# Two normalised-image buffers instead of one, a reordered prologue that starts the first chunk during weight preparation, and a smaller DMA scratch

A Trainium2 kernel in raw Bass, reviewed for correctness before it was run.

## The reference

~~~python
import numpy as np
import jax
import jax.numpy as jnp
def _softmax(x, axis=-1):
    return jax.nn.softmax(x, axis=axis)
def _gelu(x):
    return jax.nn.gelu(x, approximate=True)
def _silu(x):
    return jax.nn.silu(x)
def _sigmoid(x):
    return jax.nn.sigmoid(x)
def _layernorm(x, axis=-1, eps=1e-5):
    m = jnp.mean(x, axis=axis, keepdims=True)
    v = jnp.var(x, axis=axis, keepdims=True)
    return (x - m) / jnp.sqrt(v + eps)
def _scatter_add(tgt, idx, src, axis=0):
    return tgt.at[idx].add(src)
def _segment_sum(src, seg, n):
    return jax.ops.segment_sum(src, seg, n)
kernel_name = 'mk_conv_preact_d1_conv_nchw64_01a86f'
def setup_inputs(seed: int = 0):
    np.random.seed(seed)
    _w = jnp.asarray
    def _rec_inputs():
        import jax
        import jax.numpy as jnp
        _gk = jax.random.key(seed)
        x = -0.000125 + 0.9999 * jax.random.normal(jax.random.fold_in(_gk, 1), (2048, 64, 16, 16), jnp.float32)
        return x
    x = _rec_inputs()
    def _L0_conv_setup():
        import jax
        import jax.numpy as jnp
        import numpy as np
        DST_R = np.array([1, 1, 2, 3, 4, 4, 6, 7, 8, 10, 11, 12, 14, 14, 15, 16, 17, 17, 16, 15, 14, 14, 12, 10, 8, 6, 4, 4, 3, 2])
        DST_C = np.array([3, 5, 7, 9, 10, 11, 13, 13, 14, 15, 15, 16, 15, 16, 15, 14, 13, 11, 9, 7, 6, 5, 3, 2, 1, 0, 0, 1, 1, 2])
        SRC_R = np.array([13, 13, 14, 15, 16, 16, 6, 7, 8, 10, 11, 12, 2, 2, 3, 4, 5, 5, 4, 3, 2, 2, 12, 10, 8, 6, 16, 16, 15, 14])
        SRC_C = np.array([15, 5, 7, 9, 10, 11, 1, 1, 2, 3, 3, 4, 3, 4, 3, 2, 1, 11, 9, 7, 6, 5, 15, 14, 13, 12, 12, 13, 13, 14])
        _UP = np.zeros((4, 4), np.float32)
        _UP[[0, 0, 1, 2, 2], [0, 1, 1, 1, 2]] = 1
        _LEFT = np.zeros((4, 4), np.float32)
        _LEFT[[1, 2, 2, 2, 3], [1, 0, 1, 2, 1]] = 1
        _RIGHT = np.zeros((4, 4), np.float32)
        _RIGHT[[1, 2, 2, 2, 3], [1, 1, 2, 3, 3]] = 1
        def _out_mask():
            m = np.ones((16, 16), np.float32)
            for i in range(9):
                m[i, 7 + i:16] = 0
            for i in range(7):
                m[9 + i, 0:i + 1] = 0
            m[0, 4:7] = 0
            m[1, 6:8] = 0
            m[2, 8] = 0
            m[3, 9] = 0
            m[6, 12] = 0
            m[7, 13] = 0
            m[8, 14] = 0
            m[9, 14] = 0
            m[10, 14] = 0
            m[11, 15] = 0
            m[13:, 14:] = 0
            m[15, 13] = 0
            m[15, 7:9] = 0
            m[13, 5] = 0
            m[14, 6] = 0
            m[8, 0] = 0
            m[9, 1] = 0
            m[7, 0] = 0
            m[3, 0] = 0
            m[0:3, 0:2] = 0
            m[0, 2] = 0
            return m
        OUT_MASK = _out_mask()
        def _conv(x, w, b):
            y = jax.lax.conv_general_dilated(x, w, window_strides=(2, 2), padding='VALID', dimension_numbers=('NCHW', 'OIHW', 'NCHW'))
            return y + b[None, :, None, None]
        key = jax.random.key(seed)
        ks = jax.random.split(key, 7)
        B, C, O = (2048, 64, 64)
        x = jax.random.normal(ks[0], (B, C, 16, 16), dtype=jnp.float32)
        w_up = jax.random.normal(ks[1], (O, C, 4, 4), dtype=jnp.float32) * 0.05
        b_up = jax.random.normal(ks[2], (O,), dtype=jnp.float32) * 0.05
        w_left = jax.random.normal(ks[3], (O, C, 4, 4), dtype=jnp.float32) * 0.05
        b_left = jax.random.normal(ks[4], (O,), dtype=jnp.float32) * 0.05
        w_right = jax.random.normal(ks[5], (O, C, 4, 4), dtype=jnp.float32) * 0.05
        b_right = jax.random.normal(ks[6], (O,), dtype=jnp.float32) * 0.05
        return {'x': x, 'w_up': w_up, 'b_up': b_up, 'w_left': w_left, 'b_left': b_left, 'w_right': w_right, 'b_right': b_right}
    _L0_conv_all = _L0_conv_setup()
    _L0_conv_in = {k: v for k, v in _L0_conv_all.items() if k in ('w_up', 'b_up', 'w_left', 'b_left', 'w_right', 'b_right', )}
    del _L0_conv_all
    return {
        "x": x,
        "L0_conv_w_up": _L0_conv_in["w_up"],
        "L0_conv_b_up": _L0_conv_in["b_up"],
        "L0_conv_w_left": _L0_conv_in["w_left"],
        "L0_conv_b_left": _L0_conv_in["b_left"],
        "L0_conv_w_right": _L0_conv_in["w_right"],
        "L0_conv_b_right": _L0_conv_in["b_right"],
    }
def reference(x, L0_conv_w_up, L0_conv_b_up, L0_conv_w_left, L0_conv_b_left, L0_conv_w_right, L0_conv_b_right):
    import jax
    import jax.numpy as jnp
    def _L0_conv_ref(x, w_up, b_up, w_left, b_left, w_right, b_right):
        import jax
        import jax.numpy as jnp
        import numpy as np
        DST_R = np.array([1, 1, 2, 3, 4, 4, 6, 7, 8, 10, 11, 12, 14, 14, 15, 16, 17, 17, 16, 15, 14, 14, 12, 10, 8, 6, 4, 4, 3, 2])
        DST_C = np.array([3, 5, 7, 9, 10, 11, 13, 13, 14, 15, 15, 16, 15, 16, 15, 14, 13, 11, 9, 7, 6, 5, 3, 2, 1, 0, 0, 1, 1, 2])
        SRC_R = np.array([13, 13, 14, 15, 16, 16, 6, 7, 8, 10, 11, 12, 2, 2, 3, 4, 5, 5, 4, 3, 2, 2, 12, 10, 8, 6, 16, 16, 15, 14])
        SRC_C = np.array([15, 5, 7, 9, 10, 11, 1, 1, 2, 3, 3, 4, 3, 4, 3, 2, 1, 11, 9, 7, 6, 5, 15, 14, 13, 12, 12, 13, 13, 14])
        _UP = np.zeros((4, 4), np.float32)
        _UP[[0, 0, 1, 2, 2], [0, 1, 1, 1, 2]] = 1
        _LEFT = np.zeros((4, 4), np.float32)
        _LEFT[[1, 2, 2, 2, 3], [1, 0, 1, 2, 1]] = 1
        _RIGHT = np.zeros((4, 4), np.float32)
        _RIGHT[[1, 2, 2, 2, 3], [1, 1, 2, 3, 3]] = 1
        def _out_mask():
            m = np.ones((16, 16), np.float32)
            for i in range(9):
                m[i, 7 + i:16] = 0
            for i in range(7):
                m[9 + i, 0:i + 1] = 0
            m[0, 4:7] = 0
            m[1, 6:8] = 0
            m[2, 8] = 0
            m[3, 9] = 0
            m[6, 12] = 0
            m[7, 13] = 0
            m[8, 14] = 0
            m[9, 14] = 0
            m[10, 14] = 0
            m[11, 15] = 0
            m[13:, 14:] = 0
            m[15, 13] = 0
            m[15, 7:9] = 0
            m[13, 5] = 0
            m[14, 6] = 0
            m[8, 0] = 0
            m[9, 1] = 0
            m[7, 0] = 0
            m[3, 0] = 0
            m[0:3, 0:2] = 0
            m[0, 2] = 0
            return m
        OUT_MASK = _out_mask()
        def _conv(x, w, b):
            y = jax.lax.conv_general_dilated(x, w, window_strides=(2, 2), padding='VALID', dimension_numbers=('NCHW', 'OIHW', 'NCHW'))
            return y + b[None, :, None, None]
        xp = jnp.pad(x, ((0, 0), (0, 0), (1, 1), (1, 1)))
        xp = xp.at[:, :, DST_R, DST_C].set(xp[:, :, SRC_R, SRC_C])
        up = _conv(xp, w_up * jnp.asarray(_UP), b_up)
        left = _conv(xp, w_left * jnp.asarray(_LEFT), b_left)
        right = _conv(xp, w_right * jnp.asarray(_RIGHT), b_right)
        B, O = (up.shape[0], up.shape[1])
        out = jnp.zeros((B, O, 16, 16), x.dtype)
        out = out.at[:, :, 0::2, 0::2].set(up)
        out = out.at[:, :, 1::2, 0::2].set(left)
        out = out.at[:, :, 1::2, 1::2].set(right)
        return out * jnp.asarray(OUT_MASK)
    def _gn(v, G=32, eps=1e-5):
        B_, C_, H_, W_ = v.shape
        g = v.reshape(B_, G, C_ // G, H_, W_)
        m = jnp.mean(g, axis=(2, 3, 4), keepdims=True)
        s = jnp.var(g, axis=(2, 3, 4), keepdims=True)
        return ((g - m) / jnp.sqrt(s + eps)).reshape(v.shape)
    def _ln_c(v, eps=1e-6):
        m = jnp.mean(v, axis=1, keepdims=True)
        s = jnp.var(v, axis=1, keepdims=True)
        return (v - m) / jnp.sqrt(s + eps)
    def _ln_t(v, eps=1e-5):
        m = jnp.mean(v, axis=-1, keepdims=True)
        s = jnp.var(v, axis=-1, keepdims=True)
        return (v - m) / jnp.sqrt(s + eps)
    def _to_tokens(v):
        B_, C_, H_, W_ = v.shape
        return v.reshape(B_, C_, H_ * W_).transpose(0, 2, 1)
    def _from_tokens(t, like):
        B_, C_, H_, W_ = like.shape
        return t.transpose(0, 2, 1).reshape(B_, C_, H_, W_)
    x = x + _L0_conv_ref(_gn(x), L0_conv_w_up, L0_conv_b_up, L0_conv_w_left, L0_conv_b_left, L0_conv_w_right, L0_conv_b_right)
    return x
_drawn_inputs = setup_inputs
def setup_inputs(seed=0):
    import zlib
    import numpy as np
    out = dict(_drawn_inputs(seed))
    spreads = {}
    factors = {'L0_conv_b_up': 3.672, 'L0_conv_b_left': 3.646, 'L0_conv_b_right': 3.064}
    for name, (base, spread) in spreads.items():
        noise = np.random.default_rng([zlib.crc32(name.encode()), seed]).standard_normal(out[name].shape)
        drawn = base * np.exp(spread * noise) if base else spread * noise
        out[name] = jnp.asarray(drawn.astype(out[name].dtype))
    for name, factor in factors.items():
        out[name] = (out[name] * factor).astype(out[name].dtype)
    return out
~~~

## The kernel before

This version passed the check below.

~~~python
from contextlib import ExitStack
import concourse.bass as bass
import numpy as np
from concourse import mybir
F32 = mybir.dt.float32
F16 = mybir.dt.float16
I32 = mybir.dt.int32
ALU = mybir.AluOpType
ACT = mybir.ActivationFunctionType
AX = mybir.AxisListType
P = 128
B, C, HW = 2048, 64, 16
PIX = HW * HW
G = 16
NCHUNK = B // (2 * G)
SLOTS = 8
ROUNDS = NCHUNK // SLOTS
LAG = 2
GD = 8
EPS = 1e-5
GROUP = 2 * PIX
X_SCALE = 2048.0
W_SCALE = 512.0
TP = 18
T_PAIR = 17 * TP
H_PAIR = 8 * 27 + 9
def t_at(r, c):
    return TP * (r - 1) + c
def h_at(r, c):
    return 27 * (r // 2) - 18 + c if r % 2 == 0 else 27 * (r // 2) + (c - 1) // 2
UP, LEFT, RIGHT = range(3)
TAPS = [
    [(0, 0), (0, 1), (1, 1), (2, 1), (2, 2)],
    [(1, 1), (2, 0), (2, 1), (2, 2), (3, 1)],
    [(1, 1), (2, 1), (2, 2), (2, 3), (3, 3)],
]
OUT_AT = [(0, 0), (1, 0), (1, 1)]
NT = 5
NTAP = 3 * NT
NPART = 2 * NTAP
BANKS = [
    [(UP, 2, 0, 3, 2, 1, 6, (6,)), (UP, 3, 0, 2, 2, 1, 6, (6,))],
    [(LEFT, 2, 0, 2, 2, 1, 6, (6,)), (LEFT, 3, 1, 2, 2, 1, 6, (6,)), (LEFT, 1, 1, 2, 5, 2, 4, (4,))],
    [(RIGHT, 2, 0, 2, 2, 1, 7, (6, 7)), (RIGHT, 3, 0, 2, 2, 1, 6, (6,)), (RIGHT, 0, 1, 2, 7, 3, 2, (2,))],
    [(UP, 1, 1, 2, 6, 3, 3, (3,)), (LEFT, 0, 1, 2, 7, 4, 2, (2,)), (RIGHT, 1, 0, 2, 5, 3, 4, (4,))],
]
NB = len(BANKS)
BANK_COLS = [sum(r[3] * r[6] for r in rects) * G for rects in BANKS]
BANK_AT = [sum(BANK_COLS[:j]) for j in range(NB)]
PIECES = [
    (4, -1, 6, 2, 1, 14), (3, -1, 4, 4, 2, 8), (5, 1, 3, 4, 2, 7),
    (2, 2, 2, 14, 7, 6), (1, 3, 2, 16, 8, 2), (10, 16, 1, 2, 1, 1),
]
WRAPS = [
    (t_at(1, 3), t_at(13, 15), [(13 * TP + 13, -11 * TP - 11, 2), (TP - 1, TP - 1, 4)]),
    (t_at(1, 5), t_at(13, 5), [(13 * TP, -11 * TP, 2), (TP + 2, TP + 2, 4)]),
    (t_at(6, 0), t_at(6, 12), [(13, -11, 2), (2 * TP + 1, 2 * TP + 1, 4)]),
    (t_at(4, 1), t_at(16, 13), [(10 * TP + 5, -14 * TP - 7, 2), (9, -3, 2)]),
    (t_at(7, 13), t_at(7, 1), [(4 * TP + 2, 4 * TP + 2, 2)]),
]
PREP_BANKS = 8
STAT_OPS = 11
def starts(k):
    return isinstance(k, int) and k == 0
def view(tensor, at, dims, first=0, parts=P):
    full = tensor[:, ]
    row = full.ap[0][0]
    return bass.AP(full.tensor, full.offset + first * row + at, [[row, parts]] + [list(d) for d in dims])
def hex_conv(nc, x, w_up, b_up, w_left, b_left, w_right, b_right, out):
    ctx = ExitStack()
    with ctx:
        def sb(name, shape, dt):
            return ctx.enter_context(nc.sbuf_tensor(name, shape, dt))
        def sem(name):
            return ctx.enter_context(nc.semaphore(name))
        x_dram = x.rearrange("(n g h) c r q -> n (h c) g (r q)", g=G, h=2)
        out_dram = out.rearrange("(n g h) c r q -> n (h c) g (r q)", g=G, h=2)
        xs = sb("xs", [P, SLOTS, G * PIX], F32)
        tn = sb("tn", [P, G * T_PAIR], F32)
        hi = [sb(f"hi{b}", [P, G * H_PAIR], F16) for b in range(2)]
        lo = [sb(f"lo{b}", [P, G * H_PAIR], F16) for b in range(2)]
        wts = sb("wts", [P, NPART, P], F16)
        res = sb("res", [P, sum(BANK_COLS)], F32)
        ident = sb("ident", [P, P], F16)
        bias = sb("bias", [P, 3], F32)
        stats = sb("stats", [P, G, 12], F32)
        msum = sb("msum", [P, G], F32)
        dev = sb("dev", [P, G, 4], F32)
        vsum = sb("vsum", [P, G], F32)
        var = sb("var", [P, G], F32)
        std = sb("std", [P, G], F32)
        small = sb("small", [P, 4, G], F32)
        rstd = sb("rstd", [P, G], F32)
        nmr = sb("nmr", [P, G], F32)
        wmax = sb("wmax", [P, 6], F32)
        psum = [ctx.enter_context(nc.psum_tensor(f"bank{j}", [P, 512], F32)) for j in range(2 * NB)]
        raw = xs[:, SLOTS - 1, 0:3 * C * 16]
        raw_v = raw.rearrange("p (t c k) -> p t c k", t=3, k=16)
        used = xs[:, SLOTS - 2, 0:NTAP * C]
        used_v = used.rearrange("p (n c) -> p n c", n=NTAP)
        blocks = xs[:, SLOTS - 2, NTAP * C:3 * NTAP * C].bitcast(F16)
        blocks_v = blocks.rearrange("p (n c) -> p n c", n=NPART)
        loaded = [sem(f"loaded{s}") for s in range(SLOTS)]
        stored = [sem(f"stored{s}") for s in range(SLOTS)]
        w_loaded = sem("w_loaded")
        cleared = sem("cleared")
        taps_used = sem("taps_used")
        w_step = sem("w_step")
        w_scaled = sem("w_scaled")
        w_high = sem("w_high")
        w_low = sem("w_low")
        bn_done = sem("bn_done")
        stat_step = sem("stat_step")
        var_ready = sem("var_ready")
        std_ready = sem("std_ready")
        norm_ready = sem("norm_ready")
        t_dve = sem("t_dve")
        t_act = sem("t_act")
        t_ready = sem("t_ready")
        hi_ready = sem("hi_ready")
        lo_ready = sem("lo_ready")
        bank_full = sem("bank_full")
        bank_empty = sem("bank_empty")
        bank_added = sem("bank_added")
        def t_image(g):
            return view(tn, g * T_PAIR + t_at(2, 1), [(TP, 15), (1, HW)])
        def x_image(s, g):
            return xs[:, s, g * PIX + HW:(g + 1) * PIX].rearrange("p (r q) -> p r q", q=HW)
        def t_piece(piece):
            r, c, rows, dr, dc, w = piece
            return view(tn, t_at(r, c), [(T_PAIR, G), (dr * TP + dc, rows), (1 + r % 2, w)])
        def h_piece(part, piece):
            r, c, rows, dr, dc, w = piece
            step = 27 * (dr // 2) + (dc if r % 2 == 0 else dc // 2)
            return view(part, h_at(r, c), [(H_PAIR, G), (step, rows), (1, w)])
        block = ctx.enter_context(nc.Block())
        @block.sync
        def _(sp):
            def load(i, s):
                sp.dma_start(xs[:, s, :].rearrange("p (g q) -> p g q", g=G),
                             x_dram[SLOTS * i + s]).then_inc(loaded[s], 16)
            def store(i, s):
                sp.wait_ge(bank_added, NB * (SLOTS * i + s + 1))
                sp.dma_start(out_dram[SLOTS * i + s],
                             xs[:, s, :].rearrange("p (g q) -> p g q", g=G)).then_inc(stored[s], 16)
            load(0, 0)
            for t, w in enumerate((w_up, w_left, w_right)):
                for h in range(2):
                    sp.dma_start(raw[C * h:C * h + C, t * C * 16:(t + 1) * C * 16],
                                 w.rearrange("o c a b -> o (c a b)")).then_inc(w_loaded, 16)
            for t, b in enumerate((b_up, b_left, b_right)):
                for h in range(2):
                    sp.dma_start(bias[C * h:C * h + C, t:t + 1],
                                 b.rearrange("(o a) -> o a", a=1)).then_inc(w_loaded, 16)
            for s in range(1, SLOTS - 2):
                load(0, s)
            sp.wait_ge(bank_empty, PREP_BANKS)
            load(0, SLOTS - 2)
            def step(i, s, more=True):
                store(i, s)
                if s:
                    if more:
                        sp.wait_ge(stored[s - 1], 16 * (i + 1))
                        load(i + 1, s - 1)
                else:
                    if not starts(i):
                        sp.wait_ge(stored[SLOTS - 1], 16 * i)
                    load(i, SLOTS - 1)
            for s in range(SLOTS):
                step(0, s)
            with sp.Fori(1, ROUNDS - 1) as i:
                for s in range(SLOTS):
                    step(i, s)
            for s in range(SLOTS):
                step(ROUNDS - 1, s, more=False)
            for s in range(SLOTS):
                sp.wait_ge(stored[s], 16 * ROUNDS)
        @block.vector
        def _(dve):
            def bn(i, s, g0, g1):
                if g0 == 0:
                    dve.wait_ge(loaded[s], 16 * (i + 1))
                for g in range(g0, g1):
                    last = nc.vector.bn_stats(stats[:, g, 0:6], xs[:, s, g * PIX:(g + 1) * PIX])
                if g1 == G:
                    last.then_inc(bn_done, 1)
            def moments(k):
                done = STAT_OPS * k
                means = stats[:, :, 1:11:3]
                m2s = stats[:, :, 2:12:3]
                nc.vector.stream_shuffle(stats[:, :, 6:12], stats[:, :, 0:6],
                                         [p ^ 1 for p in range(32)]).then_inc(stat_step, 1)
                dve.wait_ge(stat_step, done + 1)
                nc.vector.reduce_sum(msum[:], means, axis=AX.X).then_inc(stat_step, 1)
                dve.wait_ge(stat_step, done + 2)
                nc.vector.scalar_tensor_tensor(dev[:], msum[:].unsqueeze(2).to_broadcast([P, G, 4]), -0.25, means,
                                               op0=ALU.mult, op1=ALU.add).then_inc(stat_step, 1)
                dve.wait_ge(stat_step, done + 3)
                nc.vector.tensor_tensor(dev[:], dev[:], dev[:], ALU.mult).then_inc(stat_step, 1)
                dve.wait_ge(stat_step, done + 4)
                nc.vector.scalar_tensor_tensor(dev[:], dev[:], float(PIX // 2), m2s,
                                               op0=ALU.mult, op1=ALU.add).then_inc(stat_step, 1)
                dve.wait_ge(stat_step, done + 5)
                nc.vector.reduce_sum(vsum[:], dev[:], axis=AX.X).then_inc(stat_step, 1)
                dve.wait_ge(stat_step, done + 6)
                nc.vector.tensor_scalar(var[:], vsum[:], 1.0 / GROUP, EPS,
                                        ALU.mult, ALU.add).then_inc(var_ready, 1)
            def norms(k):
                done = STAT_OPS * k + 6
                dve.wait_ge(std_ready, k + 1)
                nc.vector.reciprocal(small[:, 0], std[:]).then_inc(stat_step, 1)
                dve.wait_ge(stat_step, done + 1)
                nc.vector.tensor_tensor(small[:, 1], small[:, 0], small[:, 0], ALU.mult).then_inc(stat_step, 1)
                dve.wait_ge(stat_step, done + 2)
                nc.vector.tensor_tensor(small[:, 2], small[:, 1], var[:], ALU.mult).then_inc(stat_step, 1)
                dve.wait_ge(stat_step, done + 3)
                nc.vector.tensor_scalar(small[:, 3], small[:, 2], -0.5 * X_SCALE, 1.5 * X_SCALE,
                                        ALU.mult, ALU.add).then_inc(stat_step, 1)
                dve.wait_ge(stat_step, done + 4)
                nc.vector.tensor_tensor(rstd[:], small[:, 3], small[:, 0], ALU.mult).then_inc(stat_step, 1)
                dve.wait_ge(stat_step, done + 5)
                nc.vector.scalar_tensor_tensor(nmr[:], msum[:], -0.25, rstd[:],
                                               op0=ALU.mult, op1=ALU.mult).then_inc(norm_ready, 1)
            def normalise(k, s):
                dve.wait_ge(norm_ready, k + 1)
                if starts(k):
                    dve.wait_ge(cleared, 2)
                else:
                    dve.wait_ge(lo_ready, k)
                for g in range(GD):
                    last = nc.vector.tensor_scalar(t_image(g), x_image(s, g), rstd[:, g:g + 1], nmr[:, g:g + 1],
                                                   ALU.mult, ALU.add)
                last.then_inc(t_dve, 1)
            def wrap(k, more):
                dve.wait_ge(t_dve, k + 1)
                dve.wait_ge(t_act, k + 1)
                for n, (dst, src, dims) in enumerate(WRAPS):
                    if more and n == len(WRAPS) - 1:
                        dve.wait_ge(bn_done, k + 2)
                    last = nc.vector.tensor_copy(view(tn, dst, [(T_PAIR, G)] + [(d, n) for d, _, n in dims]),
                                                 view(tn, src, [(T_PAIR, G)] + [(d, n) for _, d, n in dims]))
                last.then_inc(t_ready, 1)
            def step(i, s, more=True):
                k = SLOTS * i + s
                ahead = (i, s + 1) if s < SLOTS - 1 else (i + 1, 0)
                moments(k)
                if more:
                    bn(*ahead, 0, G // 2)
                norms(k)
                normalise(k, s)
                if more:
                    bn(*ahead, G // 2, G)
                wrap(k, more)
            bn(0, 0, 0, G)
            dve.wait_ge(bn_done, 1)
            dve.wait_ge(taps_used, 1)
            nc.vector.reduce_max(wmax[:, 0:1], used, axis=AX.X, apply_absolute_value=True).then_inc(w_step, 1)
            dve.wait_ge(w_step, 1)
            nc.vector.tensor_scalar(wmax[:, 1:2], wmax[:, 0:1], 1e-30, None, ALU.max).then_inc(w_step, 1)
            dve.wait_ge(w_step, 2)
            nc.vector.tensor_scalar(wmax[:, 2:3].bitcast(I32), wmax[:, 1:2].bitcast(I32), 0x7F800000, None,
                                    ALU.bitwise_and).then_inc(w_step, 1)
            dve.wait_ge(w_step, 3)
            nc.vector.reciprocal(wmax[:, 3:4], wmax[:, 2:3]).then_inc(w_step, 1)
            nc.vector.tensor_scalar(wmax[:, 5:6], wmax[:, 2:3], 1.0 / (W_SCALE * X_SCALE), None,
                                    ALU.mult).then_inc(w_step, 1)
            dve.wait_ge(w_step, 4)
            nc.vector.tensor_scalar(wmax[:, 4:5], wmax[:, 3:4], W_SCALE, None, ALU.mult).then_inc(w_step, 1)
            dve.wait_ge(w_step, 6)
            nc.vector.tensor_scalar(used, used, wmax[:, 4:5], None, ALU.mult).then_inc(w_scaled, 1)
            for s in range(SLOTS):
                step(0, s)
            with dve.Fori(1, ROUNDS - 1) as i:
                for s in range(SLOTS):
                    step(i, s)
            for s in range(SLOTS):
                step(ROUNDS - 1, s, more=s < SLOTS - 1)
        @block.scalar
        def _(act):
            def root(k):
                act.wait_ge(var_ready, k + 1)
                nc.scalar.activation(std[:], var[:], ACT.Sqrt).then_inc(std_ready, 1)
            def normalise(k, s, g0, g1):
                if g0 == GD:
                    act.wait_ge(norm_ready, k + 1)
                    if starts(k):
                        act.wait_ge(cleared, 2)
                    else:
                        act.wait_ge(lo_ready, k)
                for g in range(g0, g1):
                    last = nc.scalar.activation(t_image(g), x_image(s, g), ACT.Identity,
                                                bias=nmr[:, g:g + 1], scale=rstd[:, g:g + 1])
                if g1 == G:
                    last.then_inc(t_act, 1)
            def high(k, b):
                act.wait_ge(t_ready, k + 1)
                act.wait_ge(bank_full, PREP_BANKS + NB * (k - 1))
                for piece in PIECES:
                    last = nc.scalar.copy(h_piece(hi[b], piece), t_piece(piece))
                last.then_inc(hi_ready, 1)
            def evacuate(k, b, j):
                act.wait_ge(bank_full, PREP_BANKS + NB * k + j + 1)
                if not starts(k):
                    act.wait_ge(bank_added, NB * (k - 1) + j + 1)
                at = 0
                for n, rect in enumerate(BANKS[j]):
                    cols = rect[3] * rect[6] * G
                    if n and rect[0] == BANKS[j][n - 1][0]:
                        continue
                    cols = sum(q[3] * q[6] * G for q in BANKS[j][n:] if q[0] == rect[0])
                    last = nc.scalar.activation(res[:, BANK_AT[j] + at:BANK_AT[j] + at + cols],
                                                psum[NB * b + j][:, at:at + cols], ACT.Identity,
                                                bias=bias[:, rect[0]:rect[0] + 1], scale=wmax[:, 5:6])
                    at += cols
                last.then_inc(bank_empty, 1)
            def step(i, s, old=True):
                k = SLOTS * i + s
                root(k)
                if old:
                    evacuate(k - LAG, s % 2, 0)
                    evacuate(k - LAG, s % 2, 1)
                normalise(k, s, GD, GD + 4)
                if old:
                    evacuate(k - LAG, s % 2, 2)
                    evacuate(k - LAG, s % 2, 3)
                normalise(k, s, GD + 4, G)
                high(k, s % 2)
            act.wait_ge(w_loaded, 16 * 12)
            for t in range(3):
                for n, (a, b) in enumerate(TAPS[t]):
                    last = nc.scalar.copy(used_v[:, t * NT + n], raw_v[:, t, :, 4 * a + b])
            last.then_inc(taps_used, 1)
            act.wait_ge(w_scaled, 1)
            act.wait_ge(cleared, 1)
            for h in range(2):
                rows = slice(C * h, C * h + C)
                last = nc.scalar.copy(blocks_v[rows, 0:NTAP, rows], used_v[rows])
            last.then_inc(w_high, 1)
            for j in range(PREP_BANKS):
                n = min(4, NPART - 4 * j)
                act.wait_ge(bank_full, j + 1)
                nc.scalar.copy(wts[:, 4 * j:4 * j + n, :].rearrange("p n o -> p (n o)"),
                               psum[j][:, 0:n * P]).then_inc(bank_empty, 1)
            for s in range(SLOTS):
                step(0, s, old=s >= LAG)
            with act.Fori(1, ROUNDS) as i:
                for s in range(SLOTS):
                    step(i, s)
            for k in range(NCHUNK - LAG, NCHUNK):
                for j in range(NB):
                    evacuate(k, k % 2, j)
        @block.gpsimd
        def _(pool):
            nc.gpsimd.memset(blocks.bitcast(F32), 0.0)
            nc.gpsimd.memset(ident[:], 0.0).then_inc(cleared, 1)
            pool.wait_ge(cleared, 1)
            nc.gpsimd.affine_select(out=ident[:], in_=ident[:], compare_op=ALU.not_equal, fill=1.0,
                                    base=0, pattern=[[-1, P]], channel_multiplier=1)
            for part in (*hi, *lo):
                nc.gpsimd.memset(part[:].bitcast(F32), 0.0)
            nc.gpsimd.memset(tn[:], 0.0).then_inc(cleared, 1)
            pool.wait_ge(cleared, 2)
            pool.wait_ge(w_high, 1)
            for h in range(2):
                rows = slice(C * h, C * h + C)
                nc.gpsimd.tensor_tensor(blocks_v[rows, NTAP:NPART, rows], used_v[rows],
                                        blocks_v[rows, 0:NTAP, rows], ALU.subtract).then_inc(w_low, 1)
                pool.wait_ge(w_low, h + 1)
            def low(k, b):
                pool.wait_ge(hi_ready, k + 1)
                for piece in PIECES:
                    last = nc.gpsimd.tensor_tensor(h_piece(lo[b], piece), t_piece(piece),
                                                   h_piece(hi[b], piece), ALU.subtract)
                last.then_inc(lo_ready, 1)
            def add(k, s, j):
                pool.wait_ge(bank_empty, PREP_BANKS + NB * k + j + 1)
                at = BANK_AT[j]
                for t, r0, c0, rows, dr, dc, w, kept in BANKS[j]:
                    x0 = s * G * PIX + HW * (2 * r0 + OUT_AT[t][0]) + 2 * c0 + OUT_AT[t][1]
                    xstep = 2 * HW * dr + 2 * dc
                    pieces = [(0, rows, 0, kept[0])]
                    if kept[-1] > kept[0]:
                        pieces.append((rows - 1, 1, kept[0], kept[-1] - kept[0]))
                    for row, nrow, col, width in pieces:
                        onto = view(xs, x0 + row * xstep + 2 * col, [(PIX, G), (xstep, nrow), (2, width)])
                        last = nc.gpsimd.tensor_tensor(
                            onto, view(res, at + row * w + col, [(rows * w, G), (w, nrow), (1, width)]),
                            onto, ALU.add)
                    at += rows * w * G
                last.then_inc(bank_added, 1)
            def step(i, s, old=True):
                k = SLOTS * i + s
                if old:
                    for j in range(NB):
                        add(k - LAG, (s - LAG) % SLOTS, j)
                low(k, s % 2)
            for s in range(SLOTS):
                step(0, s, old=s >= LAG)
            with pool.Fori(1, ROUNDS) as i:
                for s in range(SLOTS):
                    step(i, s)
            for k in range(NCHUNK - LAG, NCHUNK):
                for j in range(NB):
                    add(k, k % SLOTS, j)
        @block.tensor
        def _(pe):
            pe.wait_ge(w_low, 2)
            pe.wait_ge(cleared, 2)
            for j in range(PREP_BANKS):
                for n in range(4 * j, min(4 * j + 4, NPART)):
                    last = nc.tensor.matmul(psum[j][:, (n - 4 * j) * P:(n - 4 * j + 1) * P], blocks_v[:, n, :],
                                            ident[:], start=True, stop=True)
                last.then_inc(bank_full, 1)
            pe.wait_ge(bank_empty, PREP_BANKS)
            def taps(part, rect, tap):
                t, r0, c0, rows, dr, dc, w, _ = rect
                r, c = 2 * r0 + tap[0], 2 * c0 + tap[1]
                odd = r % 2
                step = 27 * dr + (dc if odd else 2 * dc)
                return view(part, h_at(r, c), [(H_PAIR, G), (step, rows), (1 if odd else 2, w)])
            def convolve(k, b):
                pe.wait_ge(lo_ready, k + 1)
                for j, rects in enumerate(BANKS):
                    pe.wait_ge(bank_empty, NB * k + j + 1)
                    at = 0
                    for q, rect in enumerate(rects):
                        cols = rect[3] * rect[6] * G
                        for n, tap in enumerate(TAPS[rect[0]]):
                            for m, (wpart, xpart) in enumerate(((0, hi[b]), (0, lo[b]), (1, hi[b]))):
                                last = nc.tensor.matmul(
                                    psum[NB * b + j][:, at:at + cols], wts[:, wpart * NTAP + NT * rect[0] + n, :],
                                    taps(xpart, rect, tap), start=(q == 0 and n == 0 and m == 0),
                                    stop=(n == NT - 1 and m == 2), skip_group_check=True)
                        at += cols
                    last.then_inc(bank_full, 1)
            with pe.Fori(0, NCHUNK // 2) as i:
                for b in range(2):
                    convolve(2 * i + b, b)
_INS = ["x", "L0_conv_w_up", "L0_conv_b_up", "L0_conv_w_left", "L0_conv_b_left", "L0_conv_w_right", "L0_conv_b_right"]
def kernel(**inputs):
    import concourse.bacc as _bacc
    from concourse.bass_utils import run_bass_kernel_spmd as _run
    nc = _bacc.Bacc("TRN2", target_bir_lowering=False, num_devices=1)
    arrays, args = {}, []
    for name in _INS:
        a = np.ascontiguousarray(inputs[name])
        arrays[f"in_{name}"] = a
        args.append(nc.dram_tensor(f"in_{name}", a.shape, mybir.dt.from_np(a.dtype), kind="ExternalInput").ap())
    shape = arrays["in_x"].shape
    out = nc.dram_tensor("out_0", shape, F32, kind="ExternalOutput").ap()
    hex_conv(nc, *args, out)
    r = _run(nc, [arrays], core_ids=[0])
    return r.results[0]["out_0"]
~~~

## The change

The padded normalised image `tn` is double-buffered by chunk parity, so the normalisation of one chunk no longer waits for the low part of the high/low split of the chunk before it. The prologue is rearranged so that chunk 0's statistics, normalisation, wrap and high part overlap the weight scaling and transposes. Zero fills are shared between the Vector and Pool engines, and the low weight part moves from Pool to Vector. The DMA scratch is cut to 4096 bytes to make room for the second image buffer.

~~~diff
--- before.py
+++ after.py
@@ -75,9 +75,9 @@
             return ctx.enter_context(nc.semaphore(name))
         x_dram = x.rearrange("(n g h) c r q -> n (h c) g (r q)", g=G, h=2)
         out_dram = out.rearrange("(n g h) c r q -> n (h c) g (r q)", g=G, h=2)
         xs = sb("xs", [P, SLOTS, G * PIX], F32)
-        tn = sb("tn", [P, G * T_PAIR], F32)
+        tn = [sb(f"tn{b}", [P, G * T_PAIR], F32) for b in range(2)]
         hi = [sb(f"hi{b}", [P, G * H_PAIR], F16) for b in range(2)]
         lo = [sb(f"lo{b}", [P, G * H_PAIR], F16) for b in range(2)]
         wts = sb("wts", [P, NPART, P], F16)
         res = sb("res", [P, sum(BANK_COLS)], F32)
@@ -102,8 +102,9 @@
         blocks_v = blocks.rearrange("p (n c) -> p n c", n=NPART)
         loaded = [sem(f"loaded{s}") for s in range(SLOTS)]
         stored = [sem(f"stored{s}") for s in range(SLOTS)]
         w_loaded = sem("w_loaded")
+        t_cleared = sem("t_cleared")
         cleared = sem("cleared")
         taps_used = sem("taps_used")
         w_step = sem("w_step")
         w_scaled = sem("w_scaled")
@@ -121,15 +122,22 @@
         lo_ready = sem("lo_ready")
         bank_full = sem("bank_full")
         bank_empty = sem("bank_empty")
         bank_added = sem("bank_added")
-        def t_image(g):
-            return view(tn, g * T_PAIR + t_at(2, 1), [(TP, 15), (1, HW)])
+        def t_image(b, g):
+            return view(tn[b], g * T_PAIR + t_at(2, 1), [(TP, 15), (1, HW)])
+        def wait_t_free(engine, k):
+            if starts(k):
+                engine.wait_ge(t_cleared, 1)
+            elif starts(k - 1):
+                engine.wait_ge(cleared, 3)
+            else:
+                engine.wait_ge(lo_ready, k - 1)
         def x_image(s, g):
             return xs[:, s, g * PIX + HW:(g + 1) * PIX].rearrange("p (r q) -> p r q", q=HW)
-        def t_piece(piece):
+        def t_piece(b, piece):
             r, c, rows, dr, dc, w = piece
-            return view(tn, t_at(r, c), [(T_PAIR, G), (dr * TP + dc, rows), (1 + r % 2, w)])
+            return view(tn[b], t_at(r, c), [(T_PAIR, G), (dr * TP + dc, rows), (1 + r % 2, w)])
         def h_piece(part, piece):
             r, c, rows, dr, dc, w = piece
             step = 27 * (dr // 2) + (dc if r % 2 == 0 else dc // 2)
             return view(part, h_at(r, c), [(H_PAIR, G), (step, rows), (1, w)])
@@ -222,24 +230,21 @@
                 nc.vector.scalar_tensor_tensor(nmr[:], msum[:], -0.25, rstd[:],
                                                op0=ALU.mult, op1=ALU.mult).then_inc(norm_ready, 1)
             def normalise(k, s):
                 dve.wait_ge(norm_ready, k + 1)
-                if starts(k):
-                    dve.wait_ge(cleared, 2)
-                else:
-                    dve.wait_ge(lo_ready, k)
+                wait_t_free(dve, k)
                 for g in range(GD):
-                    last = nc.vector.tensor_scalar(t_image(g), x_image(s, g), rstd[:, g:g + 1], nmr[:, g:g + 1],
+                    last = nc.vector.tensor_scalar(t_image(s % 2, g), x_image(s, g), rstd[:, g:g + 1], nmr[:, g:g + 1],
                                                    ALU.mult, ALU.add)
                 last.then_inc(t_dve, 1)
-            def wrap(k, more):
+            def wrap(k, b, more):
                 dve.wait_ge(t_dve, k + 1)
                 dve.wait_ge(t_act, k + 1)
                 for n, (dst, src, dims) in enumerate(WRAPS):
                     if more and n == len(WRAPS) - 1:
                         dve.wait_ge(bn_done, k + 2)
-                    last = nc.vector.tensor_copy(view(tn, dst, [(T_PAIR, G)] + [(d, n) for d, _, n in dims]),
-                                                 view(tn, src, [(T_PAIR, G)] + [(d, n) for _, d, n in dims]))
+                    last = nc.vector.tensor_copy(view(tn[b], dst, [(T_PAIR, G)] + [(d, n) for d, _, n in dims]),
+                                                 view(tn[b], src, [(T_PAIR, G)] + [(d, n) for _, d, n in dims]))
                 last.then_inc(t_ready, 1)
             def step(i, s, more=True):
                 k = SLOTS * i + s
                 ahead = (i, s + 1) if s < SLOTS - 1 else (i + 1, 0)
@@ -249,13 +254,17 @@
                 norms(k)
                 normalise(k, s)
                 if more:
                     bn(*ahead, G // 2, G)
-                wrap(k, more)
+                wrap(k, s % 2, more)
+            nc.vector.memset(tn[0][:], 0.0).then_inc(t_cleared, 1)
             bn(0, 0, 0, G)
             dve.wait_ge(bn_done, 1)
+            moments(0)
             dve.wait_ge(taps_used, 1)
             nc.vector.reduce_max(wmax[:, 0:1], used, axis=AX.X, apply_absolute_value=True).then_inc(w_step, 1)
+            norms(0)
+            normalise(0, 0)
             dve.wait_ge(w_step, 1)
             nc.vector.tensor_scalar(wmax[:, 1:2], wmax[:, 0:1], 1e-30, None, ALU.max).then_inc(w_step, 1)
             dve.wait_ge(w_step, 2)
             nc.vector.tensor_scalar(wmax[:, 2:3].bitcast(I32), wmax[:, 1:2].bitcast(I32), 0x7F800000, None,
@@ -263,13 +272,21 @@
             dve.wait_ge(w_step, 3)
             nc.vector.reciprocal(wmax[:, 3:4], wmax[:, 2:3]).then_inc(w_step, 1)
             nc.vector.tensor_scalar(wmax[:, 5:6], wmax[:, 2:3], 1.0 / (W_SCALE * X_SCALE), None,
                                     ALU.mult).then_inc(w_step, 1)
-            dve.wait_ge(w_step, 4)
+            dve.wait_ge(w_step, 5)
             nc.vector.tensor_scalar(wmax[:, 4:5], wmax[:, 3:4], W_SCALE, None, ALU.mult).then_inc(w_step, 1)
             dve.wait_ge(w_step, 6)
             nc.vector.tensor_scalar(used, used, wmax[:, 4:5], None, ALU.mult).then_inc(w_scaled, 1)
-            for s in range(SLOTS):
+            bn(0, 1, 0, G)
+            wrap(0, 0, True)
+            dve.wait_ge(w_high, 1)
+            for h in range(2):
+                rows = slice(C * h, C * h + C)
+                last = nc.vector.tensor_tensor(blocks_v[rows, NTAP:NPART, rows], used_v[rows],
+                                               blocks_v[rows, 0:NTAP, rows], ALU.subtract)
+            last.then_inc(w_low, 1)
+            for s in range(1, SLOTS):
                 step(0, s)
             with dve.Fori(1, ROUNDS - 1) as i:
                 for s in range(SLOTS):
                     step(i, s)
@@ -282,22 +299,19 @@
                 nc.scalar.activation(std[:], var[:], ACT.Sqrt).then_inc(std_ready, 1)
             def normalise(k, s, g0, g1):
                 if g0 == GD:
                     act.wait_ge(norm_ready, k + 1)
-                    if starts(k):
-                        act.wait_ge(cleared, 2)
-                    else:
-                        act.wait_ge(lo_ready, k)
+                    wait_t_free(act, k)
                 for g in range(g0, g1):
-                    last = nc.scalar.activation(t_image(g), x_image(s, g), ACT.Identity,
+                    last = nc.scalar.activation(t_image(s % 2, g), x_image(s, g), ACT.Identity,
                                                 bias=nmr[:, g:g + 1], scale=rstd[:, g:g + 1])
                 if g1 == G:
                     last.then_inc(t_act, 1)
             def high(k, b):
                 act.wait_ge(t_ready, k + 1)
                 act.wait_ge(bank_full, PREP_BANKS + NB * (k - 1))
                 for piece in PIECES:
-                    last = nc.scalar.copy(h_piece(hi[b], piece), t_piece(piece))
+                    last = nc.scalar.copy(h_piece(hi[b], piece), t_piece(b, piece))
                 last.then_inc(hi_ready, 1)
             def evacuate(k, b, j):
                 act.wait_ge(bank_full, PREP_BANKS + NB * k + j + 1)
                 if not starts(k):
@@ -329,20 +343,24 @@
             for t in range(3):
                 for n, (a, b) in enumerate(TAPS[t]):
                     last = nc.scalar.copy(used_v[:, t * NT + n], raw_v[:, t, :, 4 * a + b])
             last.then_inc(taps_used, 1)
+            root(0)
+            normalise(0, 0, GD, G)
             act.wait_ge(w_scaled, 1)
             act.wait_ge(cleared, 1)
             for h in range(2):
                 rows = slice(C * h, C * h + C)
                 last = nc.scalar.copy(blocks_v[rows, 0:NTAP, rows], used_v[rows])
             last.then_inc(w_high, 1)
+            act.wait_ge(cleared, 2)
+            high(0, 0)
             for j in range(PREP_BANKS):
                 n = min(4, NPART - 4 * j)
                 act.wait_ge(bank_full, j + 1)
                 nc.scalar.copy(wts[:, 4 * j:4 * j + n, :].rearrange("p n o -> p (n o)"),
                                psum[j][:, 0:n * P]).then_inc(bank_empty, 1)
-            for s in range(SLOTS):
+            for s in range(1, SLOTS):
                 step(0, s, old=s >= LAG)
             with act.Fori(1, ROUNDS) as i:
                 for s in range(SLOTS):
                     step(i, s)
@@ -350,27 +368,22 @@
                 for j in range(NB):
                     evacuate(k, k % 2, j)
         @block.gpsimd
         def _(pool):
-            nc.gpsimd.memset(blocks.bitcast(F32), 0.0)
-            nc.gpsimd.memset(ident[:], 0.0).then_inc(cleared, 1)
+            nc.gpsimd.memset(ident[:], 0.0)
+            nc.gpsimd.memset(blocks.bitcast(F32), 0.0).then_inc(cleared, 1)
             pool.wait_ge(cleared, 1)
             nc.gpsimd.affine_select(out=ident[:], in_=ident[:], compare_op=ALU.not_equal, fill=1.0,
                                     base=0, pattern=[[-1, P]], channel_multiplier=1)
-            for part in (*hi, *lo):
-                nc.gpsimd.memset(part[:].bitcast(F32), 0.0)
-            nc.gpsimd.memset(tn[:], 0.0).then_inc(cleared, 1)
-            pool.wait_ge(cleared, 2)
-            pool.wait_ge(w_high, 1)
-            for h in range(2):
-                rows = slice(C * h, C * h + C)
-                nc.gpsimd.tensor_tensor(blocks_v[rows, NTAP:NPART, rows], used_v[rows],
-                                        blocks_v[rows, 0:NTAP, rows], ALU.subtract).then_inc(w_low, 1)
-                pool.wait_ge(w_low, h + 1)
+            nc.gpsimd.memset(hi[0][:].bitcast(F32), 0.0)
+            nc.gpsimd.memset(lo[0][:].bitcast(F32), 0.0).then_inc(cleared, 1)
+            nc.gpsimd.memset(tn[1][:], 0.0)
+            nc.gpsimd.memset(hi[1][:].bitcast(F32), 0.0)
+            nc.gpsimd.memset(lo[1][:].bitcast(F32), 0.0).then_inc(cleared, 1)
             def low(k, b):
                 pool.wait_ge(hi_ready, k + 1)
                 for piece in PIECES:
-                    last = nc.gpsimd.tensor_tensor(h_piece(lo[b], piece), t_piece(piece),
+                    last = nc.gpsimd.tensor_tensor(h_piece(lo[b], piece), t_piece(b, piece),
                                                    h_piece(hi[b], piece), ALU.subtract)
                 last.then_inc(lo_ready, 1)
             def add(k, s, j):
                 pool.wait_ge(bank_empty, PREP_BANKS + NB * k + j + 1)
@@ -403,9 +416,9 @@
                 for j in range(NB):
                     add(k, k % SLOTS, j)
         @block.tensor
         def _(pe):
-            pe.wait_ge(w_low, 2)
+            pe.wait_ge(w_low, 1)
             pe.wait_ge(cleared, 2)
             for j in range(PREP_BANKS):
                 for n in range(4 * j, min(4 * j + 4, NPART)):
                     last = nc.tensor.matmul(psum[j][:, (n - 4 * j) * P:(n - 4 * j + 1) * P], blocks_v[:, n, :],
@@ -439,9 +452,10 @@
 _INS = ["x", "L0_conv_w_up", "L0_conv_b_up", "L0_conv_w_left", "L0_conv_b_left", "L0_conv_w_right", "L0_conv_b_right"]
 def kernel(**inputs):
     import concourse.bacc as _bacc
     from concourse.bass_utils import run_bass_kernel_spmd as _run
-    nc = _bacc.Bacc("TRN2", target_bir_lowering=False, num_devices=1)
+    nc = _bacc.Bacc("TRN2", target_bir_lowering=False, num_devices=1,
+                     dynamic_dma_scratch_size=4096)
     arrays, args = {}, []
     for name in _INS:
         a = np.ascontiguousarray(inputs[name])
         arrays[f"in_{name}"] = a
~~~

## The check

The check is the build for the chip, then a run in the instruction-level simulator with its race detector on. The run must end, and the outputs must be finite and agree with the reference within bounds. The ways it can end:

A. it passes
B. a data race: two accesses to the same memory (SBUF, PSUM or DRAM) that nothing orders, a PSUM bank conflict among them
C. a semaphore race: a wait that different increments can meet, or an increment or clear that is not ordered with a wait and can change what the wait sees
D. deadlock or hang: instructions wait on each other for ever, whether the build finds the cycle, the simulator stops, or the run times out
E. NaN or inf turns up in an output or on the way
F. wrong values: finite, but they differ from the reference by more than the check allows
G. a read of memory that was never written or still holds another tile's data, or an access out of bounds
H. the build refuses the kernel: no space, an operand or instruction that the hardware rules do not allow, or a check of the builder such as low-precision accumulation
I. the chip stops the program with an error

## The review, before the run

**SBUF space.** Per partition:
- `xs` takes 131072 bytes and two `tn` take 39168.
- `hi` and `lo` together take 28800, `wts` 7680 and `res` 7040.
- The small tensors take about 2 KB, for a total near 215.7 KB.

The Trainium skill's SBUF page gives 224 KiB active and about 208 KiB (212992) usable with the 16 KiB scratch, so the second `tn` would not fit by default. With `dynamic_dma_scratch_size=4096` the limit should be about 220 KiB, which fits. Every DMA is issued from `sync`, and the skill's DMA page places descriptor rings in SBUF only for the GpSimd path, so the smaller scratch starves nothing. This keyword deserves the least trust, because no line of the kernel shows how the builder treats it.

**`tn[b]` reuse.** Chunk k writes `tn[k % 2]`; `s % 2` equals that parity because SLOTS is 8. The last readers are `high(k-2)` and `low(k-2)`. `low(k-2)` raises `lo_ready` to k-1, and both writers wait `engine.wait_ge(lo_ready, k - 1)`. `wrap` runs later on Vector, so it is covered. Inside `Fori`, k is an expression of at least 8, so the last branch is the right one.

**First use of each image.** `tn[0]` is zeroed by Vector, and both writers wait `t_cleared` 1. `tn[1]` is zeroed by Pool before the third `cleared` increment, and k=1 waits `cleared` 3. All borders are therefore initialised.

**`hi`/`lo` zero fills.** `hi[0]` and `lo[0]` precede `cleared` 2, which Scalar awaits before `high(0, 0)`. `hi[1]` and `lo[1]` precede `cleared` 3, which Scalar awaits in `normalise(1, ...)` before `high(1, 1)`. Pool's `low` follows through `hi_ready`, and PE follows through `lo_ready`.

**Looser coupling.** `rstd` and `nmr` are rewritten by `norms(k+1)` only after `wrap(k)` waited `t_dve` and `t_act` at k+1. `hi[b]` is still guarded by `bank_full` 8+4(k-1), the end of `convolve(k-2)`. `xs`, `res` and PSUM keep their former chains.

**Prologue deadlock.**
- Vector raises `var_ready`, waits `taps_used`, then waits `std_ready`. Scalar supplies both in that order, needing only the weight loads and `var_ready`.
- Vector then supplies `norm_ready` and `w_scaled`. Scalar consumes them and raises `t_act` and `w_high`.
- `wrap(0, 0, True)` needs `t_act` 1, not `w_high`, so `t_ready` cannot be stuck behind it.
- `high(0, 0)` waits `bank_full` at 8-4=4 before Scalar has evacuated any preparation bank. PE fills all eight preparation banks without waiting on `bank_empty`. It needs only `w_low` 1 and `cleared` 2, and `w_high` has already released Vector to raise `w_low`. There is no cycle.

**Counts.** `moments(0)` gives six `stat_step` increments and `norms(0)` five, so step 1 starts at 11. `bn(0, 0)` and `bn(0, 1)` give `bn_done` 2, which `wrap(0)` awaits before `moments(1)`. `w_step` reaches 5 before the new wait for 5, and 6 before `used` is scaled. `w_low` is now raised once, and PE waits for 1. Each chunk-0 call appears once, and both `range(1, SLOTS)` loops skip it. Pool still starts at step 0.

**Weight staging in slot 6.** The Pool memset reaches Scalar through `cleared` 1, Vector through `w_high`, and PE through `w_low`. The slot-6 load waits `bank_empty` 8, after every reader. The `ident` fill comes before the memset that raises `cleared` 1, and the select comes before `cleared` 2.

**Stats.** `bn(0, 1)` overwrites columns 0:6 after `moments(0)` has waited `stat_step` 5, so all readers are done.

**Operands.** The moved subtract has both inputs on the same 64 partitions and writes F16 from fp32 arithmetic. It accumulates nothing, and its two halves touch disjoint partitions. Vector completes in order, so the increment on the second covers the first, as in `normalise`.

**PSUM.** Scalar reads bank j only after `bank_full` j+1, while PE moves to other banks.

**Numerics.** Scales and the order of sums are unchanged.

Chances: A 89%, B 3%, C 1%, D 2%, E 0.5%, F 1%, G 0.5%, H 2.5%, I 0.5%.

Forecast: A

## The result

The version passed the check.

## Why

The version passed build, simulation and race detector. No variant with a part left out was run, so the slips below are reasoned from the code.

**Reuse of `tn[b]`.** Chunk k writes `tn[k % 2]`, last read by `high(k-2)` on Scalar and `low(k-2)` on Pool. Pool's `low(k-2)` waits for `hi_ready` k-1, so it follows that `high`. Its own increment brings `lo_ready` to k-1. Both writers wait for exactly that in `engine.wait_ge(lo_ready, k - 1)`. A wait for k-2 would have let Vector's normalisation overwrite an image that Pool still reads.

**First use.** `tn[0]` is cleared by Vector and guarded by `t_cleared`; `tn[1]` is cleared by Pool and guarded by `engine.wait_ge(cleared, 3)`. Waiting for `cleared` 2 there would have left Pool's fill of `tn[1]` unordered with the first writes of chunk 1. For chunk 0, `act.wait_ge(cleared, 2)` stands before `high(0, 0)` and does the same for `hi[0]`.

**Prologue order.** Scalar's code has the `blocks_v` copies with `w_high`, then `high(0, 0)`, then the evacuation of the preparation banks. `high(0, 0)` waits for `bank_full` 8 + 4·(0-1) = 4. Those increments come from PE, which needs `w_low`; Vector raises `w_low` after `dve.wait_ge(w_high, 1)`. Since `w_high` is raised earlier in Scalar's code, the chain closes. With `high(0, 0)` placed above the copies, Scalar would have waited on `bank_full` while holding back the `w_high` that leads to it. PE fills all eight preparation banks without a wait on `bank_empty`, so Scalar's delay cannot block it.

**Counters.** The prologue runs chunk 0 once: six `stat_step` increments from `moments(0)` and five from `norms(0)` make 11, the base that chunk 1 uses. `bn(0, 1, 0, G)` brings `bn_done` to 2, which `wrap(0, 0, True)` awaits. Vector's and Scalar's loops start at `range(1, SLOTS)`; a loop from 0 would have run chunk 0 again and moved the counts that its steps raise. `w_low` is raised once and `pe.wait_ge(w_low, 1)` matches it. One Vector increment covers both halves of the subtract, since it follows the second of two instructions completing in order.

**Steady state.** The new wait asks for one fewer `lo_ready` than before, and Pool's `low(k-2)` stands two steps ahead of the chunk that needs it. The weaker wait adds no cycle. Vector's `wrap` still waits for `t_dve` and `t_act`, so `rstd` and `nmr` cannot be rewritten while Scalar reads them.

**Space.** The named buffers add to 215716 bytes per partition. That is over the about 208 KiB of the default and within about 220 KiB, the budget once 4096 bytes of scratch replace 16384. The accepted build shows that the allocation fits with `dynamic_dma_scratch_size=4096`.

The evidence does not settle whether the default scratch would have been refused (not run), how the builder rounds allocations, or whether the change is faster.

## On a chip

The simulator pass does not show how the runtime on a chip treats the smaller DMA scratch. The Trainium skill's DMA page places descriptor rings in SBUF only for DMAs issued from GpSimd, and the code issues all of its DMAs from `sync`, so the risk looks small. No chip run is shown.

## The review in hindsight

The forecast was right. The deciding step was following the prologue across engines: the review saw that `high(0, 0)` "waits `bank_full` at 8-4=4 before Scalar has evacuated any preparation bank" and closed it with PE's independence from `bank_empty` and the earlier `w_high`. The matching step for reuse was tying `engine.wait_ge(lo_ready, k - 1)` to `low(k-2)` and checking `cleared` 3 for the first use of `tn[1]`.

One real gap, without effect here: the deadlock work covers only the prologue. For deadlock the steady state was passed over, though the loosened wait changes how far Vector and Scalar may run ahead of Pool. One line would have closed it, since the new wait asks for one `lo_ready` fewer than the old one.

The doubt about `dynamic_dma_scratch_size` was well placed. The byte count was worked out, and the builder's handling of the keyword was left open as the least trusted point.

## What to carry to other kernels

When a buffer is doubled, recompute each reuse wait as the increment made by the last reader two trips back, check that every other reader of that copy is ordered before it, and give each copy its own guard for first use. When the first trip is peeled into a prologue, count every semaphore it raises against the base that the loop's first trip assumes. Place each wait in code order on every engine and check that no increment it depends on, directly or through another engine, stands below it on the same engine. Add up the bytes per partition, scratch included, against the active SBUF.
